# A change to a kernel

A Trainium2 kernel in raw Bass. Each change is traced through the code before it is run; then its result is given, and at the end why.

## The kernel

This version passes the check below. Parts that the changes do not touch are left out, as marked.

~~~python
from contextlib import ExitStack
import numpy as np
import concourse.bass as bass
from concourse import mybir
F32 = mybir.dt.float32
BF16 = mybir.dt.bfloat16
I32 = mybir.dt.int32
U32 = mybir.dt.uint32
ALU = mybir.AluOpType
ACT = mybir.ActivationFunctionType
AX = mybir.AxisListType
P = 128
JT = 4
GROUP = JT * P
# ... lines 15 to 21 stand in the diff
class Chain:
    def __init__(self, engine, sem, done):
        self.engine, self.sem, self.done, self.n = engine, sem, done, 0
    def link(self, instruction, wait=None):
        self.n += 1
        instruction.then_inc(self.sem, 1)
        if wait:
            wait(self.engine, self.sem, self.done + self.n)
        else:
            self.engine.wait_ge(self.sem, self.done + self.n)
def moe_gnn(nc, x, adj_t, epsilon, g_w1, vectors, g_w2, f_wg, f_bg, f_w1, f_w2, f_b2, out):
    T, D = x.shape
    H = g_w1.shape[1]
    E = f_wg.shape[1]
    NODES = adj_t.shape[1]
    C = H // P
    G = T // GROUP
    BPT = P // NODES
    KE = TOP_K * E
# ... lines 41 to 44 left out
    BLOCK = 2 * C * P + C + P
    OB1, OB2 = 2 * C * P, 2 * C * P + C
    NV = vectors.shape[0]
    GB1, GRW, GB2, FB1 = 0, C, 2 * C, 2 * C + 1
    assert D == P and C == 4 and BPT == 2 and G % 2 == 0 and TILES % 2 == 1 and HT == 2
    with ExitStack() as ctx:
        def sb(name, shape, dt=F32):
            return ctx.enter_context(nc.sbuf_tensor(name, shape, dt))
        def sem(name):
            return ctx.enter_context(nc.semaphore(name))
        rows = nc.dram_tensor("dispatched_rows", (DUMMY + SLOTS, ROW), F32).ap()
        ident = sb("ident", [P, P])
        eps_ident = sb("eps_ident", [P, P])
        ones = sb("ones", [P, P])
        ones_bf = sb("ones_bf", [P, P], BF16)
        before = sb("before", [P, P], BF16)
        neg_half = sb("neg_half", [P, JT])
        expert_no = sb("expert_no", [P, E])
        tile_no = sb("tile_no", [P, TILES])
        region_base = sb("region_base", [P, KE])
        token_no = sb("token_no", [P, JT], I32)
        pad_rows = sb("pad_rows", [P, HT, ROW])
        eps_col = sb("eps_col", [P, 1])
        bg_all = sb("bg_all", [P, E])
        w1g = sb("w1g", [P, H])
        w2g = sb("w2g", [P, C, P])
        wg = sb("wg", [P, E])
        vec_rows = sb("vec_rows", [NV, P])
        vec_cols = sb("vec_cols", [P, NV])
        experts = sb("experts", [P, E * BLOCK])
        xs = sb("xs", [P, G * JT, P])
        adj_blocks = sb("adj_blocks", [P, 2, JT, P])
        stats1 = sb("stats1", [P, JT, 6])
        stats2 = sb("stats2", [P, JT, 6])
        mv1 = sb("mv1", [P, JT, 2])
        mv2 = sb("mv2", [P, JT, 2])
        var1 = sb("var1", [P, JT])
        var2 = sb("var2", [P, JT])
# ... lines 83 to 89 stand in the diff
        mean_sq = sb("mean_sq", [P, JT])
        rrms = sb("rrms", [P, JT])
        rrms_diag = sb("rrms_diag", [P, JT, P])
        rrms_all = sb("rrms_all", [P, GROUP])
        normed = sb("normed", [P, C, GROUP])
        hidden = sb("hidden", [P, C, GROUP])
        gnn_t = sb("gnn_t", [P, GROUP])
        payload = sb("payload", [P, 2, JT, ROW])
        xn2_t = sb("xn2_t", [P, GROUP])
        logits = sb("logits", [P, JT, E])
        top_vals = sb("top_vals", [P, JT, 8])
        top_idx = sb("top_idx", [P, JT, 8], U32)
        top_no = sb("top_no", [P, JT, TOP_K])
        gap = sb("gap", [P, JT])
        half_tanh = sb("half_tanh", [P, JT])
        chosen = sb("chosen", [P, 2, JT * KE], BF16)
        next_row = sb("next_row", [P, KE])
        row_cand = sb("row_cand", [P, JT, KE])
        row_f = sb("row_f", [P, JT * TOP_K])
        row_idx = sb("row_idx", [P, 2, JT * TOP_K], I32)
# ... lines 110 to 116 left out
        passed = sb("passed", [P, TILES, E])
        skipped = sb("skipped", [P, TILES, E])
        tile_expert = sb("tile_expert", [P, TILES])
        tile_row = sb("tile_row", [P, TILES])
        over = sb("over", [P, TILES])
        expert_tab = sb("expert_tab", [P, NT], I32)
# ... lines 123 to 129 stand in the diff
        ps_h = ctx.enter_context(nc.psum_tensor("ps_h", [P, C, 512], F32))
        ps_a = ctx.enter_context(nc.psum_tensor("ps_a", [P, 512], F32))
        ps_b = ctx.enter_context(nc.psum_tensor("ps_b", [P, 512], F32))
        ps_c = ctx.enter_context(nc.psum_tensor("ps_c", [P, 512], F32))
        ps_d = ctx.enter_context(nc.psum_tensor("ps_d", [P, 512], F32))
        MS, LG, PR, TO = 0, 8, 64, 192
# ... lines 136 to 140 left out
        x_loaded = [sem(f"x_loaded{b}") for b in range(2)]
        adj_loaded = [sem(f"adj_loaded{b}") for b in range(2)]
        ln1_chain = sem("ln1_chain")
        var1_ready = sem("var1_ready")
        rstd1_ready = sem("rstd1_ready")
        xn_ready = sem("xn_ready")
# ... lines 147 to 152 stand in the diff
        ms_done = sem("ms_done")
        ms_ready = sem("ms_ready")
        rrms_ready = sem("rrms_ready")
        diag_ready = sem("diag_ready")
        spread_done = sem("spread_done")
        spread_copied = sem("spread_copied")
        normed_ready = sem("normed_ready")
        hidden_ready = sem("hidden_ready")
        gnn_done = sem("gnn_done")
        gnn_copied = sem("gnn_copied")
        gnn_turned = sem("gnn_turned")
        x2_ready = sem("x2_ready")
        x2_stored = sem("x2_stored")
        ln2_chain = sem("ln2_chain")
        var2_ready = sem("var2_ready")
        rstd2_ready = sem("rstd2_ready")
        xn2_ready = sem("xn2_ready")
        xn2_turned = sem("xn2_turned")
        xn2_copied = sem("xn2_copied")
        logits_done = sem("logits_done")
        gate_chain = sem("gate_chain")
        gap_ready = sem("gap_ready")
        tanh_ready = sem("tanh_ready")
        chosen_ready = sem("chosen_ready")
        prefix_done = sem("prefix_done")
        prefix_read = sem("prefix_read")
        row_chain = sem("row_chain")
        rows_ready = sem("rows_ready")
        dispatched = [sem(f"dispatched{b}") for b in range(2)]
# ... lines 182 to 185 left out
        slots_loaded = [sem(f"slots_loaded{r}") for r in range(RING)]
        slots_turned = sem("slots_turned")
        slots_copied = sem("slots_copied")
        block_ready = sem("block_ready")
        fh_done = sem("fh_done")
        gelu_ready = sem("gelu_ready")
        y_done = sem("y_done")
        y_chain = sem("y_chain")
        y_ready = sem("y_ready")
        added = [sem(f"added{r}") for r in range(RING)]
        def wait_apart(engine, semaphore, value):
            if not isinstance(value, int):
# ... lines 198 to 213 stand in the diff
                start = min(start + RING, last)
            for i in range(first, start):
                tile(i, i % RING)
            if last > start:
                with engine.Fori(0, (last - start) // RING) as turn_no:
                    for d in range(RING):
# ... lines 220 to 225 left out
        def _(sp):
            for dst, src in (
                (w1g[:], g_w1), (w2g[:], g_w2.rearrange("(c p) d -> p c d", p=P)),
                (wg[:], f_wg), (vec_rows[:], vectors),
                (eps_col[:], epsilon.to_broadcast([P, 1])), (bg_all[:], f_bg.to_broadcast([P, E])),
# ... lines 231 to 238 stand in the diff
                for h in range(BPT):
                    half = slice(h * NODES, (h + 1) * NODES)
                    sp.dma_start(adj_blocks[half, b, :, half],
                                 adj_view[h, :, bass.ds(t * JT, JT), :]).then_inc(adj_loaded[b], 16)
            load_x(0, 0)
            load_x(1, 1)
# ... lines 245 to 250 stand in the diff
                sp.dma_start(blk[:, H:2 * H].rearrange("p (c d) -> p c d", c=C),
                             f_w2[e].rearrange("(c p) d -> p c d", p=P)).then_inc(experts_loaded, 16)
# ... lines 253 to 263 stand in the diff
            steps(sp, step)
            sp.wait_ge(pool_consts, 3)
            sp.dma_start(rows[DUMMY:DUMMY + SLOTS, :].rearrange("(h p) c -> p h c", p=P),
                         pad_rows[:]).then_inc(padded, 16)
            sp.wait_ge(ends_ready, 1)
            for g in range(KE):
                end = sp.value_load(region_end[0:1, g:g + 1], min_val=0, max_val=DUMMY - SLOTS)
                sp.dma_start(rows[bass.ds(end, SLOTS), :].rearrange("(h p) c -> p h c", p=P),
                             pad_rows[:]).then_inc(padded, 16)
            def load_slots(i, r):
                if not isinstance(i, int) or i >= RING:
                    sp.wait_ge(added[r], 16 * HT // RING * (i - r))
                start = sp.value_load(row_tab[0:1, bass.ds(i, 1)], min_val=0, max_val=DUMMY)
                sp.dma_start(slot_rows[:, r, :, :],
                             rows[bass.ds(start, SLOTS), :].rearrange("(h p) c -> p h c", p=P)
                             ).then_inc(slots_loaded[r], 16)
            sp.wait_ge(tables_ready, 1)
            sp.wait_ge(padded, 16 * (KE + 1))
            for b in range(2):
                sp.wait_ge(dispatched[b], 16 * JT * TOP_K * (G // 2))
            tiles(sp, 0, RING, load_slots)
            tiles(sp, RING, NT, load_slots)
            sp.wait_ge(x2_stored, 16 * G)
            for r in range(RING):
                sp.wait_ge(added[r], 16 * HT * len(range(r, NT, RING)))
        @block.gpsimd
        def _(pool):
            pool.memset(adj_blocks[:], 0.0).then_inc(pool_consts, 1)
# ... lines 292 to 301 left out
            pool.iota(token_no[:], [[P, JT]], base=0, channel_multiplier=1)
            pool.iota(top_no[:, 0, 0:1], [[1, 1]], base=0, channel_multiplier=0,
                      allow_small_or_imprecise_dtypes=True).then_inc(pool_consts, 1)
            pool.wait_ge(pool_consts, 2)
            pool.memset(pad_rows[:, :, TOKEN:TOKEN + 1].bitcast(I32), T).then_inc(pool_consts, 1)
            pool.affine_select(out=ident[:], in_=ident[:], compare_op=ALU.not_equal, fill=1.0,
# ... lines 308 to 337 stand in the diff
                for h in range(HT):
                    pool.indirect_dma_start(
                        out, bass.IndirectOffsetOnAxis(slot_rows[:, r, h, TOKEN:TOKEN + 1].bitcast(I32), 0),
                        y_out[:, r, h, :], None, bounds_check=T - 1, oob_is_err=False,
                        compute_op=ALU.add).then_inc(added[r], 16)
            pool.wait_ge(x2_stored, 16 * G)
            tiles(pool, 0, TILES, add_tile)
            for r in range(RING):
                pool.wait_ge(added[r], 16 * HT * len(range(r, TILES, RING)))
            tiles(pool, TILES, NT, add_tile)
        @block.tensor
        def _(pe):
# ... lines 350 to 377 stand in the diff
                    for d in range(1, JT):
                        pe.matmul(ps_d[:, PR + d * KE:PR + W], ones_bf[:], ch[:, 0:W - d * KE],
                                  start=False, stop=(d == JT - 1))
                    for j in range(JT):
# ... lines 382 to 432 stand in the diff
                if not isinstance(i, int) or i >= 2:
                    pe.wait_ge(slots_copied, i - 1)
                for h in range(HT):
                    mm = pe.transpose((ps_a, ps_d)[r % 2][:, h * P:(h + 1) * P],
                                      slot_rows[:, r, h, 0:P], ident[:])
                mm.then_inc(slots_turned, 1)
            def layer1(i, r):
                b = r % 2
                pe.wait_ge(slots_copied, i + 1)
# ... lines 442 to 448 stand in the diff
            def layer2(i, r):
                b = r % 2
                y = (ps_b, ps_c)[b]
                pe.wait_ge(gelu_ready, C * i + C)
                if not isinstance(i, int) or i >= 2:
                    pe.wait_ge(y_chain, i - 1)
# ... lines 455 to 461 stand in the diff
                turn(i + 1, (r + 1) % RING)
                layer1(i, r)
                layer2(i - 1, (r - 1) % RING)
# ... lines 465 to 467 left out
            tiles(pe, 1, NT - 1, tile)
            layer1(NT - 1, (NT - 1) % RING)
            layer2(NT - 2, (NT - 2) % RING)
# ... lines 471 to 521 stand in the diff
                if not isinstance(i, int) or i >= 2:
                    act.wait_ge(fh_done, 2 * (i - 1))
                act.copy(slot_t[:, r % 2, :], (ps_a, ps_d)[r % 2][:, 0:SLOTS]).then_inc(slots_copied, 1)
            def gelu(i, r):
                b = r % 2
                if not isinstance(i, int) or i >= 2:
                    act.wait_ge(y_done, i - 1)
                for c in range(C):
# ... lines 530 to 536 stand in the diff
            copy_slots(0, 0)
            tiles(act, 0, NT - 1, tile)
            gelu(NT - 1, (NT - 1) % RING)
        @block.vector
        def _(dve):
# ... lines 542 to 544 left out
            dve.tensor_copy(vec_cols[:], ps_d[:, 0:NV]).then_inc(dve_consts, 1)
            dve.tensor_scalar(eps_ident[:], ident[:], eps_col[:, 0:1], None, ALU.mult).then_inc(dve_consts, 1)
# ... lines 547 to 552 left out
            def layer_norm_stats(source, stats, mv, var, chain):
                for j in range(JT):
                    m = dve.bn_stats(stats[:, j, :], source(j))
                chain.link(m, wait_apart)
                for j in range(JT):
# ... lines 558 to 689 stand in the diff
            chain.link(dve.tensor_copy(region_end[:], next_row[:]))
            dve.memset(zeros_e[:], 0.0).then_inc(ends_ready, 1)
            chain.link(dve.tensor_tensor(tiles_f[:], next_row[:], region_base[:], ALU.subtract))
            chain.link(dve.tensor_scalar(count_i[:], tiles_f[:], float(SLOTS - 1), None, ALU.add))
            chain.link(dve.tensor_scalar(tiles_i[:], count_i[:], SLOTS.bit_length() - 1, None,
# ... lines 695 to 701 left out
            for k in range(TOP_K):
# ... lines 703 to 716 left out
                chain.link(dve.scalar_tensor_tensor(tile_row[:], tile_row[:], float(k * E * REGION), over[:],
                                                    ALU.add, ALU.add))
                dve.tensor_scalar(expert_tab[:, tab], tile_expert[:], float(E - 1), float(BLOCK), ALU.min, ALU.mult)
                chain.link(dve.tensor_scalar(row_tab[:, tab], tile_row[:], float(DUMMY), None, ALU.min))
            dve.wait_ge(experts_loaded, 16 * 3 * E)
            dve.tensor_copy(experts[:].rearrange("p (e w) -> p e w", e=E)[:, :, OB1:OB1 + C],
                            vec_cols[:, FB1:FB1 + E * C].rearrange("p (e c) -> p e c", e=E)
# ... lines 724 to 739 stand in the diff
                    dve.wait_ge(added[r], 16 * HT // RING * (i - r))
                dve.tensor_tensor(y_out[:, r, :, :], y_bias[:, r, :, :],
                                  slot_rows[:, r, :, WEIGHT + k:WEIGHT + k + 1].to_broadcast([P, HT, P]),
                                  ALU.mult).then_inc(y_ready, 1)
# ... lines 744 to 755 left out
    E = L0_ffn_Wg.shape[1]
# ... lines 757 to 780 left out
~~~

## The check

Each version is built for the chip and then run in the instruction-level simulator with its race detector on. The run must end, and the outputs must be finite and agree with the reference within bounds. A version can fail by a data race, a semaphore race, a deadlock, NaN or inf, wrong values, a read of memory that it has not written, or a refusal by the build. The simulator fills memory that was never written with NaN and refuses most reads of bytes that still belong to an earlier tile.

## Change 1, to the kernel above

~~~diff
--- before.py
+++ after.py
@@ -15,7 +15,8 @@
 SLOTS = 256
 HT = SLOTS // P
 TOP_K = 2
-RING = 4
+RING = 8
+BLOCKS = 4
 LN_EPS = 1e-5
 RMS_EPS = 1e-6
 TOKEN, WEIGHT, ROW = P, P + 1, P + 3
@@ -83,7 +84,8 @@
         rstd1 = sb("rstd1", [P, JT])
         rstd2 = sb("rstd2", [P, JT])
         xn = sb("xn", [P, 2, JT, P])
-        agg = sb("agg", [P, GROUP])
+        agg = sb("agg", [P, 2, GROUP])
+        h_bias = sb("h_bias", [P, 2, C, GROUP])
         squares = sb("squares", [P, C, GROUP])
         sq_pair = sb("sq_pair", [P, 2, GROUP])
         sq_sum = sb("sq_sum", [P, GROUP])
@@ -123,7 +125,7 @@
         row_tab = sb("row_tab", [P, NT], I32)
         slot_rows = sb("slot_rows", [P, RING, HT, ROW])
         slot_t = sb("slot_t", [P, 2, SLOTS])
-        block_w = sb("block_w", [P, RING, BLOCK])
+        block_w = sb("block_w", [P, BLOCKS, BLOCK])
         gelu_t = sb("gelu_t", [P, 2, C, SLOTS])
         y_bias = sb("y_bias", [P, RING, HT, P])
         y_out = sb("y_out", [P, RING, HT, P])
@@ -147,6 +149,7 @@
         agg_done = sem("agg_done")
         agg_copied = sem("agg_copied")
         h_done = sem("h_done")
+        h_copied = sem("h_copied")
         squares_ready = sem("squares_ready")
         sq_chain = sem("sq_chain")
         sq_sum_ready = sem("sq_sum_ready")
@@ -198,16 +201,19 @@
                 value = engine.to_reg(value)
                 engine.wait_ge(pool_consts, 1)
             engine.wait_ge(semaphore, value)
-        def live(t, s):
+        def live(t):
             return not isinstance(t, int) or 0 <= t < G
         def steps(engine, step):
-            for s in range(4):
+            for s in range(-3, 4):
                 step(s, s % 2)
-            with engine.Fori(2, G // 2 - 1) as pair:
+            with engine.Fori(2, G // 2 - 2) as pair:
                 step(pair * 2, 0)
                 step(pair * 2 + 1, 1)
-            for s in range(G - 2, G + 2):
+            for s in range(G - 4, G + 2):
                 step(s, s % 2)
+        def after(engine, semaphore, value):
+            if not isinstance(value, int) or value >= 1:
+                engine.wait_ge(semaphore, value)
         def tiles(engine, first, last, tile):
             start = first + (last - first) % RING
             while start < min(RING + 1, last):
@@ -231,8 +237,7 @@
             ):
                 sp.dma_start(dst, src).then_inc(consts_loaded, 16)
             def load_x(t, b):
-                if not isinstance(t, int) or t >= 2:
-                    sp.wait_ge(x_loaded[b], 8 * (t - b))
+                after(sp, x_loaded[b], 8 * (t - b))
                 sp.dma_start(xs[:, bass.ds(t * JT, JT), :],
                              x_view[:, bass.ds(t * JT, JT), :]).then_inc(x_loaded[b], 16)
             def load_adj(t, b):
@@ -245,6 +250,8 @@
             sp.wait_ge(pool_consts, 1)
             load_adj(0, 0)
             load_adj(1, 1)
+            load_x(2, 0)
+            load_x(3, 1)
             for e in range(E):
                 blk = experts[:, e * BLOCK:(e + 1) * BLOCK]
                 sp.dma_start(blk[:, 0:H], f_w1[e]).then_inc(experts_loaded, 16)
@@ -253,11 +260,12 @@
                 sp.dma_start(blk[:, OB2:OB2 + P],
                              f_b2[e:e + 1, :].to_broadcast([P, P])).then_inc(experts_loaded, 16)
             def step(s, b):
-                if live(s + 2, s):
-                    load_x(s + 2, b)
-                    sp.wait_ge(agg_done, s + 1)
-                    load_adj(s + 2, b)
-                if live(s - 1, s):
+                if live(s + 4) and (not isinstance(s, int) or s >= -2):
+                    sp.wait_ge(agg_done, s + 3)
+                    load_adj(s + 4, b)
+                    if not isinstance(s, int) or s >= 0:
+                        load_x(s + 4, b)
+                if live(s - 1):
                     sp.wait_ge(x2_ready, s)
                     sp.dma_start(out_view[:, bass.ds((s - 1) * JT, JT), :],
                                  xs[:, bass.ds((s - 1) * JT, JT), :]).then_inc(x2_stored, 16)
@@ -308,30 +316,28 @@
                                base=0, pattern=[[-1, P]], channel_multiplier=1)
             pool.affine_select(out=before[:], in_=before[:], compare_op=ALU.is_ge, fill=1.0,
                                base=0, pattern=[[-1, P]], channel_multiplier=1).then_inc(pool_consts, 1)
-            def rsqrt1(t):
-                pool.wait_ge(var1_ready, t + 1)
-                if not isinstance(t, int) or t >= 1:
-                    pool.wait_ge(xn_ready, t)
-                pool.tensor_tensor(rstd1[:], var1[:], neg_half[:], ALU.pow).then_inc(rstd1_ready, 1)
             def step(s, b):
-                if live(s, s):
+                if live(s):
                     pool.wait_ge(ms_ready, s + 1)
+                    after(pool, diag_ready, s)
                     pool.tensor_tensor(rrms[:], mean_sq[:], neg_half[:],
                                        ALU.pow).then_inc(rrms_ready, 1)
-                if live(s - 1, s):
+                if live(s + 3):
+                    pool.wait_ge(var1_ready, s + 4)
+                    after(pool, xn_ready, s + 3)
+                    pool.tensor_tensor(rstd1[:], var1[:], neg_half[:],
+                                       ALU.pow).then_inc(rstd1_ready, 1)
+                if live(s - 1):
                     pool.wait_ge(var2_ready, s)
+                    after(pool, xn2_ready, s - 1)
                     pool.tensor_tensor(rstd2[:], var2[:], neg_half[:],
                                        ALU.pow).then_inc(rstd2_ready, 1)
-                if live(s + 2, s):
-                    rsqrt1(s + 2)
-                if live(s - 2, s):
+                if live(s - 2):
                     wait_apart(pool, rows_ready, s - 1)
                     for jk in range(JT * TOP_K):
                         pool.indirect_dma_start(
                             rows, bass.IndirectOffsetOnAxis(row_idx[:, b, jk:jk + 1], 0),
                             payload[:, b, jk // TOP_K, :], None).then_inc(dispatched[b], 16)
-            rsqrt1(0)
-            rsqrt1(1)
             steps(pool, step)
             def add_tile(i, r):
                 wait_apart(pool, y_ready, i + 1)
@@ -350,28 +356,33 @@
             pe.wait_ge(consts_loaded, 16 * 6)
             pe.wait_ge(pool_consts, 4)
             pe.transpose(ps_d[:, 0:NV], vec_rows[:], ident[0:NV, 0:NV]).then_inc(vecs_turned, 1)
-            def aggregate(t, b):
-                pe.wait_ge(adj_loaded[b], 16 * (t - b) + 32)
-                pe.wait_ge(xn_ready, t + 1)
-                if not isinstance(t, int) or t >= 1:
-                    pe.wait_ge(agg_copied, t)
-                if not isinstance(t, int) or t >= 2:
-                    pe.wait_ge(x2_ready, t - 1)
-                for j in range(JT):
-                    cols = ps_b[:, j * P:(j + 1) * P]
-                    pe.matmul(cols, xn[:, b, j, :], adj_blocks[:, b, j, :], start=True, stop=False)
-                    mm = pe.matmul(cols, xn[:, b, j, :], eps_ident[:], start=False, stop=True)
-                mm.then_inc(agg_done, 1)
             def step(s, b):
-                if live(s, s):
-                    pe.wait_ge(agg_copied, s + 1)
+                if live(s - 1):
+                    after(pe, x2_ready, s - 1)
                     for c in range(C):
-                        if not isinstance(s, int) or s >= 1:
-                            pe.wait_ge(normed_ready, C * (s - 1) + c + 1)
-                        pe.matmul(ps_h[:, c, :], w1g[:, c * P:(c + 1) * P], agg[:],
-                                  start=True, stop=True).then_inc(h_done, 1)
-                if live(s - 2, s):
+                        pe.wait_ge(hidden_ready, C * (s - 1) + c + 1)
+                        mm = pe.matmul(ps_a[:], w2g[:, c, :], hidden[:, c, :],
+                                       start=(c == 0), stop=(c == C - 1))
+                    mm.then_inc(gnn_done, 1)
+                if live(s):
+                    pe.wait_ge(sq_sum_ready, s + 1)
+                    after(pe, chosen_ready, s - 1)
+                    for j in range(JT):
+                        mm = pe.matmul(ps_d[:, MS + j:MS + j + 1], sq_sum[:, j * P:(j + 1) * P],
+                                       ones[:, 0:1], start=True, stop=True)
+                    mm.then_inc(ms_done, 1)
+                if live(s + 2):
+                    pe.wait_ge(adj_loaded[b], 16 * (s + 2 - b) + 32)
+                    pe.wait_ge(xn_ready, s + 3)
+                    after(pe, xn2_copied, s - 1)
+                    for j in range(JT):
+                        cols = ps_b[:, j * P:(j + 1) * P]
+                        pe.matmul(cols, xn[:, b, j, :], adj_blocks[:, b, j, :], start=True, stop=False)
+                        mm = pe.matmul(cols, xn[:, b, j, :], eps_ident[:], start=False, stop=True)
+                    mm.then_inc(agg_done, 1)
+                if live(s - 2):
                     pe.wait_ge(chosen_ready, s - 1)
+                    pe.wait_ge(ms_ready, min(s + 1, G) if isinstance(s, int) else s + 1)
                     ch = chosen[:, b, :]
                     W = JT * KE
                     pe.matmul(ps_d[:, PR:PR + W], before[:], ch, start=True, stop=False)
@@ -382,51 +393,36 @@
                         mm = pe.matmul(ps_d[:, TO:TO + KE], ones_bf[:], ch[:, j * KE:(j + 1) * KE],
                                        start=(j == 0), stop=(j == JT - 1))
                     mm.then_inc(prefix_done, 1)
-                if live(s - 1, s):
-                    if not isinstance(s, int) or s >= 2:
-                        pe.wait_ge(gnn_copied, s - 1)
-                    for c in range(C):
-                        pe.wait_ge(hidden_ready, C * (s - 1) + c + 1)
-                        mm = pe.matmul(ps_a[:], w2g[:, c, :], hidden[:, c, :],
-                                       start=(c == 0), stop=(c == C - 1))
-                    mm.then_inc(gnn_done, 1)
-                if live(s, s):
-                    pe.wait_ge(sq_sum_ready, s + 1)
-                    if not isinstance(s, int) or s >= 2:
-                        pe.wait_ge(prefix_read, s - 1)
-                    for j in range(JT):
-                        mm = pe.matmul(ps_d[:, MS + j:MS + j + 1], sq_sum[:, j * P:(j + 1) * P],
-                                       ones[:, 0:1], start=True, stop=True)
-                    mm.then_inc(ms_done, 1)
-                if live(s - 1, s):
+                if live(s - 1):
                     pe.wait_ge(gnn_copied, s)
-                    if not isinstance(s, int) or s + 1 <= G:
-                        pe.wait_ge(agg_copied, min(s + 1, G) if isinstance(s, int) else s + 1)
-                    for j in range(JT):
-                        mm = pe.transpose(ps_b[:, j * P:(j + 1) * P], gnn_t[:, j * P:(j + 1) * P], ident[:])
+                    for j in range(JT):
+                        mm = pe.transpose(ps_a[:, j * P:(j + 1) * P], gnn_t[:, j * P:(j + 1) * P], ident[:])
                     mm.then_inc(gnn_turned, 1)
-                if live(s, s):
+                if live(s):
                     pe.wait_ge(diag_ready, s + 1)
-                    if not isinstance(s, int) or s >= 2:
-                        pe.wait_ge(xn2_copied, s - 1)
+                    after(pe, spread_copied, s)
                     pe.matmul(ps_c[:], ones[:], rrms_diag[:].rearrange("p j n -> p (j n)"),
                               start=True, stop=True).then_inc(spread_done, 1)
-                if live(s + 1, s):
-                    aggregate(s + 1, 1 - b)
-                if live(s - 1, s):
+                if live(s + 1):
+                    pe.wait_ge(agg_copied, s + 2)
+                    for c in range(C):
+                        after(pe, squares_ready, C * s + c + 1)
+                        pe.matmul(ps_h[:, c, :], w1g[:, c * P:(c + 1) * P], agg[:, 1 - b, :],
+                                  start=True, stop=True).then_inc(h_done, 1)
+                if live(s - 1):
                     pe.wait_ge(xn2_ready, s)
-                    pe.wait_ge(spread_copied, min(s + 1, G) if isinstance(s, int) else s + 1)
-                    for j in range(JT):
-                        mm = pe.transpose(ps_c[:, j * P:(j + 1) * P], payload[:, 1 - b, j, 0:P], ident[:])
+                    pe.wait_ge(agg_copied, min(s + 3, G) if isinstance(s, int) else s + 3)
+                    for j in range(JT):
+                        mm = pe.transpose(ps_b[:, j * P:(j + 1) * P], payload[:, 1 - b, j, 0:P], ident[:])
                     mm.then_inc(xn2_turned, 1)
                     pe.wait_ge(xn2_copied, s)
                     pe.wait_ge(ms_ready, min(s + 1, G) if isinstance(s, int) else s + 1)
+                    after(pe, prefix_read, s - 1)
                     for j in range(JT):
                         mm = pe.matmul(ps_d[:, LG + j * E:LG + (j + 1) * E], xn2_t[:, j * P:(j + 1) * P],
                                        wg[:], start=True, stop=True)
                     mm.then_inc(logits_done, 1)
             pe.wait_ge(dve_consts, 3)
-            aggregate(0, 0)
             steps(pe, step)
             def turn(i, r):
                 pe.wait_ge(slots_loaded[r], 16 // RING * (i - r) + 16)
@@ -442,7 +438,7 @@
                 pe.wait_ge(block_ready, i + 1)
                 for c in range(C):
                     mm = pe.matmul(ps_h[:, 2 * b + c // 2, (c % 2) * SLOTS:(c % 2 + 1) * SLOTS],
-                                   block_w[:, r, c * P:(c + 1) * P], slot_t[:, b, :],
+                                   block_w[:, r % BLOCKS, c * P:(c + 1) * P], slot_t[:, b, :],
                                    start=True, stop=True)
                     if c % 2:
                         mm.then_inc(fh_done, 1)
@@ -455,7 +451,7 @@
                 for h in range(HT):
                     for c in range(C):
                         mm = pe.matmul(y[:, h * P:(h + 1) * P], gelu_t[:, b, c, h * P:(h + 1) * P],
-                                       block_w[:, r, H + c * P:H + (c + 1) * P],
+                                       block_w[:, r % BLOCKS, H + c * P:H + (c + 1) * P],
                                        start=(c == 0), stop=(c == C - 1))
                 mm.then_inc(y_done, 1)
             def tile(i, r):
@@ -471,51 +467,53 @@
             layer2(NT - 1, (NT - 1) % RING)
         @block.scalar
         def _(act):
-            def copy_agg(t):
-                act.wait_ge(agg_done, t + 1)
-                if not isinstance(t, int) or t >= 1:
-                    act.wait_ge(h_done, C * t)
-                act.copy(agg[:], ps_b[:]).then_inc(agg_copied, 1)
             def step(s, b):
-                if live(s, s):
-                    if not isinstance(s, int) or s >= 1:
-                        act.wait_ge(sq_sum_ready, s)
-                    for c in range(C):
-                        act.wait_ge(h_done, C * s + c + 1)
-                        act.activation(squares[:, c, :], ps_h[:, c, :], ACT.Square,
-                                       bias=vec_cols[:, GB1 + c:GB1 + c + 1]).then_inc(squares_ready, 1)
-                if live(s - 1, s):
+                if live(s - 2):
+                    act.wait_ge(gap_ready, s - 1)
+                    after(act, rows_ready, s - 2)
+                    act.activation(half_tanh[:], gap[:], ACT.Tanh, scale=0.5).then_inc(tanh_ready, 1)
+                if live(s - 1):
                     act.wait_ge(gnn_done, s)
-                    if not isinstance(s, int) or s >= 2:
-                        act.wait_ge(gnn_turned, s - 1)
+                    after(act, gnn_turned, s - 1)
                     act.activation(gnn_t[:], ps_a[:], ACT.Identity,
                                    bias=vec_cols[:, GB2:GB2 + 1]).then_inc(gnn_copied, 1)
-                if live(s, s):
+                if live(s + 2):
+                    act.wait_ge(agg_done, s + 3)
+                    after(act, h_done, C * (s + 1))
+                    act.copy(agg[:, b, :], ps_b[:]).then_inc(agg_copied, 1)
+                if live(s):
                     act.wait_ge(spread_done, s + 1)
-                    if not isinstance(s, int) or s >= 1:
-                        act.wait_ge(normed_ready, C * s)
+                    after(act, normed_ready, C * s)
                     act.copy(rrms_all[:], ps_c[:]).then_inc(spread_copied, 1)
-                if live(s + 1, s):
-                    copy_agg(s + 1)
-                if live(s - 1, s):
+                def hidden_chunk(c):
+                    act.wait_ge(h_done, C * (s + 1) + c + 1)
+                    if c == 0:
+                        after(act, normed_ready, C * s)
+                        after(act, sq_sum_ready, s + 1)
+                    act.activation(h_bias[:, 1 - b, c, :], ps_h[:, c, :], ACT.Identity,
+                                   bias=vec_cols[:, GB1 + c:GB1 + c + 1]).then_inc(h_copied, 1)
+                    act.activation(squares[:, c, :], ps_h[:, c, :], ACT.Square,
+                                   bias=vec_cols[:, GB1 + c:GB1 + c + 1]).then_inc(squares_ready, 1)
+                def silu_chunk(c):
+                    act.wait_ge(normed_ready, C * s + c + 1)
+                    if c == 0:
+                        after(act, gnn_done, s)
+                    act.activation(hidden[:, c, :], normed[:, c, :], ACT.Silu,
+                                   scale=vec_cols[:, GRW + c:GRW + c + 1]).then_inc(hidden_ready, 1)
+                for work, group, c in (
+                    (hidden_chunk, s + 1, 0), (hidden_chunk, s + 1, 1), (silu_chunk, s, 0),
+                    (hidden_chunk, s + 1, 2), (silu_chunk, s, 1), (hidden_chunk, s + 1, 3),
+                ):
+                    if live(group):
+                        work(c)
+                if live(s - 1):
                     act.wait_ge(xn2_turned, s)
-                    if not isinstance(s, int) or s >= 2:
-                        act.wait_ge(logits_done, s - 1)
-                    act.copy(xn2_t[:], ps_c[:]).then_inc(xn2_copied, 1)
-                if live(s, s):
-                    if not isinstance(s, int) or s >= 1:
-                        act.wait_ge(gnn_done, s)
-                    for c in range(C):
-                        act.wait_ge(normed_ready, C * s + c + 1)
-                        act.activation(hidden[:, c, :], normed[:, c, :], ACT.Silu,
-                                       scale=vec_cols[:, GRW + c:GRW + c + 1]).then_inc(hidden_ready, 1)
-                if live(s - 1, s):
-                    act.wait_ge(gap_ready, s)
-                    if not isinstance(s, int) or s >= 2:
-                        act.wait_ge(rows_ready, s - 1)
-                    act.activation(half_tanh[:], gap[:], ACT.Tanh, scale=0.5).then_inc(tanh_ready, 1)
+                    after(act, logits_done, s - 1)
+                    act.copy(xn2_t[:], ps_b[:]).then_inc(xn2_copied, 1)
+                if live(s):
+                    silu_chunk(2)
+                    silu_chunk(3)
             act.wait_ge(dve_consts, 3)
-            copy_agg(0)
             steps(act, step)
             def copy_slots(i, r):
                 act.wait_ge(slots_turned, i + 1)
@@ -530,7 +528,7 @@
                     act.wait_ge(fh_done, 2 * i + c // 2 + 1)
                     act.activation(gelu_t[:, b, c, :],
                                    ps_h[:, 2 * b + c // 2, (c % 2) * SLOTS:(c % 2 + 1) * SLOTS], ACT.Gelu,
-                                   bias=block_w[:, r, OB1 + c:OB1 + c + 1]).then_inc(gelu_ready, 1)
+                                   bias=block_w[:, r % BLOCKS, OB1 + c:OB1 + c + 1]).then_inc(gelu_ready, 1)
             def tile(i, r):
                 copy_slots(i + 1, (r + 1) % RING)
                 gelu(i, r)
@@ -558,132 +556,115 @@
                     m = dve.bn_aggr(mv[:, j, :], stats[:, j, :])
                 chain.link(m)
                 return dve.tensor_scalar(var[:], mv[:, :, 1], LN_EPS, None, ALU.add)
-            def ln1_stats(t, b):
-                wait_apart(dve, x_loaded[b], 8 * (t - b) + 16)
-                if not isinstance(t, int) or t >= 1:
-                    dve.wait_ge(rstd1_ready, t)
-                layer_norm_stats(lambda j: xs[:, bass.ds(t * JT + j, 1), :].rearrange("p a d -> p (a d)"),
-                                 stats1, mv1, var1, Chain(dve, ln1_chain, t * 2)).then_inc(var1_ready, 1)
-            def ln1_apply(t, b):
-                dve.wait_ge(rstd1_ready, t + 1)
-                if not isinstance(t, int) or t >= 2:
-                    dve.wait_ge(agg_done, t - 1)
-                for j in range(JT):
-                    m = dve.tensor_scalar(xn[:, b, j, :],
-                                          xs[:, bass.ds(t * JT + j, 1), :].rearrange("p a d -> p (a d)"),
-                                          mv1[:, j, 0:1], rstd1[:, j:j + 1], ALU.subtract, ALU.mult)
-                m.then_inc(xn_ready, 1)
-            def gate(t, b):
-                chain = Chain(dve, gate_chain, t * 4)
-                dve.wait_ge(logits_done, t + 1)
-                chain.link(dve.tensor_tensor(
-                    logits[:], ps_d[:, LG:LG + JT * E].rearrange("p (j e) -> p j e", j=JT),
-                    bg_all[:].rearrange("p (a e) -> p a e", a=1).to_broadcast([P, JT, E]), ALU.add), wait_apart)
-                for j in range(JT):
-                    m = dve.max(top_vals[:, j, :], logits[:, j, :])
-                chain.link(m, wait_apart)
-                for j in range(JT):
-                    m = dve.max_index(top_idx[:, j, :], top_vals[:, j, :], logits[:, j, :])
-                if not isinstance(t, int) or t >= 1:
-                    dve.wait_ge(tanh_ready, t)
-                dve.tensor_tensor(gap[:], top_vals[:, :, 0], top_vals[:, :, 1],
-                                  ALU.subtract).then_inc(gap_ready, 1)
-                chain.link(m)
-                chain.link(dve.tensor_copy(top_no[:], top_idx[:, :, 0:TOP_K]))
-                if not isinstance(t, int) or t >= 2:
-                    dve.wait_ge(prefix_done, t - 1)
-                for k in range(TOP_K):
-                    m = dve.tensor_tensor(
-                        chosen[:, b, :].rearrange("p (j k e) -> p j k e", j=JT, k=TOP_K)[:, :, k, :],
-                        top_no[:, :, k:k + 1].to_broadcast([P, JT, E]),
-                        expert_no[:].rearrange("p (a e) -> p a e", a=1).to_broadcast([P, JT, E]),
-                        ALU.is_equal)
-                m.then_inc(chosen_ready, 1)
-            def place(t, b):
-                chain = Chain(dve, row_chain, t * 4)
-                dve.wait_ge(prefix_done, t + 1)
-                chain.link(dve.tensor_tensor(
-                    row_cand[:], ps_d[:, PR:PR + JT * KE].rearrange("p (j g) -> p j g", j=JT),
-                    next_row[:].rearrange("p (a g) -> p a g", a=1).to_broadcast([P, JT, KE]), ALU.add))
-                dve.tensor_tensor(next_row[:], next_row[:], ps_d[:, TO:TO + KE],
-                                  ALU.add).then_inc(prefix_read, 1)
-                chain.link(dve.tensor_tensor(
-                    row_cand[:], row_cand[:], chosen[:, b, :].rearrange("p (j g) -> p j g", j=JT), ALU.mult))
-                chain.link(dve.tensor_reduce(
-                    row_f[:], row_cand[:].rearrange("p j (k e) -> p (j k) e", k=TOP_K), AX.X, ALU.add))
-                dve.wait_ge(tanh_ready, t + 1)
-                for k in range(TOP_K):
-                    dve.tensor_scalar(payload[:, b, :, WEIGHT + k], half_tanh[:], 0.5 - k, 0.5,
-                                      ALU.mult, ALU.add)
-                dve.tensor_copy(payload[:, b, :, TOKEN].bitcast(I32), token_no[:])
-                chain.link(dve.tensor_copy(row_idx[:, b, :], row_f[:]))
-                dve.tensor_scalar(token_no[:], token_no[:], float(GROUP), None, ALU.add).then_inc(rows_ready, 1)
+            def rows_of(t, j):
+                return xs[:, bass.ds(t * JT + j, 1), :].rearrange("p a d -> p (a d)")
             def step(s, b):
-                if live(s - 2, s):
-                    place(s - 2, b)
-                if live(s, s):
+                if live(s):
                     dve.wait_ge(squares_ready, C * s + C)
-                    chain = Chain(dve, sq_chain, s * 1)
+                    chain = Chain(dve, sq_chain, s)
                     chain.link(dve.tensor_tensor(sq_pair[:], squares[:, 0:2, :], squares[:, 2:4, :], ALU.add))
-                    if not isinstance(s, int) or s >= 1:
-                        dve.wait_ge(ms_done, s)
+                    after(dve, ms_done, s)
                     dve.tensor_tensor(sq_sum[:], sq_pair[:, 0, :], sq_pair[:, 1, :],
                                       ALU.add).then_inc(sq_sum_ready, 1)
-                if live(s - 1, s):
-                    dve.wait_ge(gnn_turned, s)
-                    x2 = xs[:, bass.ds((s - 1) * JT, JT), :]
-                    dve.tensor_tensor(x2, x2, ps_b[:].rearrange("p (j d) -> p j d", j=JT),
-                                      ALU.add).then_inc(x2_ready, 1)
-                if live(s, s):
+                if live(s - 2):
+                    chain = Chain(dve, gate_chain, (s - 2) * 4)
+                    dve.wait_ge(logits_done, s - 1)
+                    chain.link(dve.tensor_tensor(
+                        logits[:], ps_d[:, LG:LG + JT * E].rearrange("p (j e) -> p j e", j=JT),
+                        bg_all[:].rearrange("p (a e) -> p a e", a=1).to_broadcast([P, JT, E]), ALU.add),
+                        wait_apart)
+                    for j in range(JT):
+                        m = dve.max(top_vals[:, j, :], logits[:, j, :])
+                    chain.link(m, wait_apart)
+                    for j in range(JT):
+                        m = dve.max_index(top_idx[:, j, :], top_vals[:, j, :], logits[:, j, :])
+                    after(dve, tanh_ready, s - 2)
+                    dve.tensor_tensor(gap[:], top_vals[:, :, 0], top_vals[:, :, 1],
+                                      ALU.subtract).then_inc(gap_ready, 1)
+                    chain.link(m)
+                    chain.link(dve.tensor_copy(top_no[:], top_idx[:, :, 0:TOP_K]))
+                    after(dve, prefix_done, s - 3)
+                    for k in range(TOP_K):
+                        m = dve.tensor_tensor(
+                            chosen[:, b, :].rearrange("p (j k e) -> p j k e", j=JT, k=TOP_K)[:, :, k, :],
+                            top_no[:, :, k:k + 1].to_broadcast([P, JT, E]),
+                            expert_no[:].rearrange("p (a e) -> p a e", a=1).to_broadcast([P, JT, E]),
+                            ALU.is_equal)
+                    m.then_inc(chosen_ready, 1)
+                if live(s):
                     dve.wait_ge(ms_done, s + 1)
-                    if not isinstance(s, int) or s >= 1:
-                        dve.wait_ge(rrms_ready, s)
+                    after(dve, rrms_ready, s)
                     dve.tensor_scalar(mean_sq[:], ps_d[:, MS:MS + JT], 1.0 / H, RMS_EPS,
                                       ALU.mult, ALU.add).then_inc(ms_ready, 1)
-                if live(s - 1, s):
-                    wait_apart(dve, x2_ready, s)
-                    if not isinstance(s, int) or s >= 2:
-                        dve.wait_ge(rstd2_ready, s - 1)
-                    layer_norm_stats(
-                        lambda j: xs[:, bass.ds((s - 1) * JT + j, 1), :].rearrange("p a d -> p (a d)"),
-                        stats2, mv2, var2, Chain(dve, ln2_chain, (s - 1) * 2)).then_inc(var2_ready, 1)
-                if live(s, s):
+                if live(s + 3):
+                    wait_apart(dve, x_loaded[1 - b], 8 * (s + 3 - (1 - b)) + 16)
+                    after(dve, rstd1_ready, s + 3)
+                    layer_norm_stats(lambda j: rows_of(s + 3, j), stats1, mv1, var1,
+                                     Chain(dve, ln1_chain, (s + 3) * 2)).then_inc(var1_ready, 1)
+                if live(s):
                     dve.wait_ge(rrms_ready, s + 1)
-                    if not isinstance(s, int) or s >= 1:
-                        dve.wait_ge(spread_done, s)
+                    after(dve, spread_done, s)
                     dve.tensor_tensor(
                         rrms_diag[:], ident[:].rearrange("p (a n) -> p a n", a=1).to_broadcast([P, JT, P]),
                         rrms[:].rearrange("p (j a) -> p j a", a=1).to_broadcast([P, JT, P]),
                         ALU.mult).then_inc(diag_ready, 1)
-                if live(s + 2, s):
-                    ln1_stats(s + 2, b)
-                if live(s - 1, s):
+                if live(s - 2):
+                    chain = Chain(dve, row_chain, (s - 2) * 4)
+                    dve.wait_ge(prefix_done, s - 1)
+                    chain.link(dve.tensor_tensor(
+                        row_cand[:], ps_d[:, PR:PR + JT * KE].rearrange("p (j g) -> p j g", j=JT),
+                        next_row[:].rearrange("p (a g) -> p a g", a=1).to_broadcast([P, JT, KE]), ALU.add))
+                    dve.tensor_tensor(next_row[:], next_row[:], ps_d[:, TO:TO + KE],
+                                      ALU.add).then_inc(prefix_read, 1)
+                    chain.link(dve.tensor_tensor(
+                        row_cand[:], row_cand[:], chosen[:, b, :].rearrange("p (j g) -> p j g", j=JT),
+                        ALU.mult))
+                    chain.link(dve.tensor_reduce(
+                        row_f[:], row_cand[:].rearrange("p j (k e) -> p (j k) e", k=TOP_K), AX.X, ALU.add))
+                    dve.wait_ge(tanh_ready, s - 1)
+                    for k in range(TOP_K):
+                        dve.tensor_scalar(payload[:, b, :, WEIGHT + k], half_tanh[:], 0.5 - k, 0.5,
+                                          ALU.mult, ALU.add)
+                    dve.tensor_copy(payload[:, b, :, TOKEN].bitcast(I32), token_no[:])
+                    chain.link(dve.tensor_copy(row_idx[:, b, :], row_f[:]))
+                    dve.tensor_scalar(token_no[:], token_no[:], float(GROUP), None,
+                                      ALU.add).then_inc(rows_ready, 1)
+                if live(s - 1):
+                    dve.wait_ge(gnn_turned, s)
+                    x2 = xs[:, bass.ds((s - 1) * JT, JT), :]
+                    dve.tensor_tensor(x2, x2, ps_a[:].rearrange("p (j d) -> p j d", j=JT),
+                                      ALU.add).then_inc(x2_ready, 1)
+                    wait_apart(dve, x2_ready, s)
+                    after(dve, rstd2_ready, s - 1)
+                    layer_norm_stats(lambda j: rows_of(s - 1, j), stats2, mv2, var2,
+                                     Chain(dve, ln2_chain, (s - 1) * 2)).then_inc(var2_ready, 1)
+                def normed_chunk(c):
+                    dve.tensor_tensor(normed[:, c, :], h_bias[:, b, c, :], rrms_all[:],
+                                      ALU.mult).then_inc(normed_ready, 1)
+                if live(s):
+                    dve.wait_ge(h_copied, C * s + C)
+                    dve.wait_ge(spread_copied, s + 1)
+                    after(dve, hidden_ready, C * s)
+                    normed_chunk(0)
+                    normed_chunk(1)
+                if live(s - 1):
                     dve.wait_ge(rstd2_ready, s)
-                    if not isinstance(s, int) or s >= 3:
-                        dve.wait_ge(dispatched[1 - b], (s - 2 + b) * (8 * JT * TOP_K) if not isinstance(s, int)
-                                    else 16 * JT * TOP_K * ((s - 2 + b) // 2))
-                    for j in range(JT):
-                        m = dve.tensor_scalar(payload[:, 1 - b, j, 0:P],
-                                              xs[:, bass.ds((s - 1) * JT + j, 1), :].rearrange("p a d -> p (a d)"),
+                    after(dve, dispatched[1 - b], 8 * JT * TOP_K * (s - 2 + b))
+                    for j in range(JT):
+                        m = dve.tensor_scalar(payload[:, 1 - b, j, 0:P], rows_of(s - 1, j),
                                               mv2[:, j, 0:1], rstd2[:, j:j + 1], ALU.subtract, ALU.mult)
                     m.then_inc(xn2_ready, 1)
-                if live(s, s):
-                    dve.wait_ge(spread_copied, s + 1)
-                    if not isinstance(s, int) or s >= 1:
-                        dve.wait_ge(hidden_ready, C * s)
-                    for c in range(C):
-                        dve.scalar_tensor_tensor(normed[:, c, :], ps_h[:, c, :],
-                                                 vec_cols[:, GB1 + c:GB1 + c + 1], rrms_all[:],
-                                                 ALU.add, ALU.mult).then_inc(normed_ready, 1)
-                if live(s + 2, s):
-                    ln1_apply(s + 2, b)
-                if live(s - 1, s):
-                    gate(s - 1, 1 - b)
+                if live(s):
+                    normed_chunk(2)
+                    normed_chunk(3)
+                if live(s + 3):
+                    dve.wait_ge(rstd1_ready, s + 4)
+                    after(dve, agg_done, s + 2)
+                    for j in range(JT):
+                        m = dve.tensor_scalar(xn[:, 1 - b, j, :], rows_of(s + 3, j),
+                                              mv1[:, j, 0:1], rstd1[:, j:j + 1], ALU.subtract, ALU.mult)
+                    m.then_inc(xn_ready, 1)
             dve.wait_ge(dve_consts, 3)
-            ln1_stats(0, 0)
-            ln1_apply(0, 0)
-            ln1_stats(1, 1)
-            ln1_apply(1, 1)
             steps(dve, step)
             chain = Chain(dve, table_chain, 0)
             dve.wait_ge(rows_ready, G)
@@ -724,16 +705,15 @@
                             ).then_inc(tables_ready, 1)
             dve.wait_ge(tables_ready, 1)
             def copy_block(i, r):
-                if not isinstance(i, int) or i >= RING:
-                    dve.wait_ge(y_done, i - RING + 1)
+                after(dve, y_done, i - BLOCKS + 1)
                 at = dve.value_load(expert_tab[0:1, bass.ds(i, 1)], min_val=0, max_val=(E - 1) * BLOCK)
-                dve.tensor_copy(block_w[:, r, :], experts[:, bass.ds(at, BLOCK)]).then_inc(block_ready, 1)
+                dve.tensor_copy(block_w[:, r % BLOCKS, :], experts[:, bass.ds(at, BLOCK)]).then_inc(block_ready, 1)
             def finish(i, r, k):
                 y = (ps_b, ps_c)[r % 2]
                 dve.wait_ge(y_done, i + 1)
                 dve.tensor_tensor(
                     y_bias[:, r, :, :], y[:, 0:SLOTS].rearrange("p (h d) -> p h d", h=HT),
-                    block_w[:, r, OB2:OB2 + P].rearrange("p (a d) -> p a d", a=1).to_broadcast([P, HT, P]),
+                    block_w[:, r % BLOCKS, OB2:OB2 + P].rearrange("p (a d) -> p a d", a=1).to_broadcast([P, HT, P]),
                     ALU.add).then_inc(y_chain, 1)
                 dve.wait_ge(y_chain, i + 1)
                 if not isinstance(i, int) or i >= RING:
~~~

### Trace

1. Hunks in order.
- Constants: `RING` 4→8, new `BLOCKS = 4`.
- SBUF: `agg` becomes two slots, `h_bias` is new, `block_w` is sized by `BLOCKS`.
- Semaphore `h_copied` is new.
- `live(t)`, `steps` from -3 with a shorter `Fori`, and the helper `after`.
- SP: x groups 2 and 3 are loaded early, then adj and x four groups ahead.
- Pool: three rsqrts reordered, `diag_ready` and `xn2_ready` waits added.
- PE: the step is reordered. Aggregation of group s+2 goes to `ps_b`, turned gnn to `ps_a`, turned xn2 to `ps_b`.
- ACT: `h_bias` copies, interleaved squares and Silu.
- DVE: gate moves to group s-2, `normed` reads `h_bias`.
- Experts: `r % BLOCKS`.

2. Step coverage. The static head is s=-3..3, `Fori(2, G//2-2)` gives s=4..G-5, and the tail is G-4..G+1. The last symbolic `s + 4` is G-1, so every `live` that is true for a symbolic s is honest. The parities -3→1, -2→0, -1→1 match. No step is lost or doubled.

3. SP counts. `load_x(2, 0)` waits 8*2=16, which is one load. `load_x(4, 0)` waits 32, which is two. `load_adj(2)` at s=-2 waits `agg_done` 1, group 0 being the last reader of slot 0. PE then waits 16*2+32=64, two pairs of DMAs. At s=G-5 the last adj is G-1. The counts agree, and each new load starts after its semaphore's earlier increments arrived.

4. Can the engines block each other? Middle step s:
- DVE's `sq_sum` needs squares of group s from ACT step s-1. The gate needs `logits_done` s-1 from PE step s-1.
- PE's MS needs both of those. `ms_done` frees `mean_sq`, Pool gives `rrms`, and diag follows.
- PE aggregation needs `xn_ready` s+3 from DVE step s-1 and `xn2_copied` s-1 from ACT step s-1. Prefix follows, then the turn, which needs `gnn_copied`, which needs `gnn_done` at the head of PE's step.
- ACT copies agg, then spread. DVE's `normed` chunks 0 and 1 free Silu 0 and 1. DVE's xn2 precedes `normed` 2 and 3, as ACT's xn2 copy precedes Silu 2 and 3.
- PE's xn2 turn needs `agg_copied` s+3, done earlier in ACT's step.
No cycle appears.

5. Slot reuse in SBUF. `agg[:, b]` for group s+2 is written after `h_done` C*(s+1), the reads of group s. `h_bias[:, 1 - b]` for group s+1 is written after `normed_ready` C*s, the reads of group s-1. `squares` waits `sq_sum_ready` s+1. `xn[:, 1 - b]` for s+3 waits `agg_done` s+2. The payload wait 8*JT*TOP_K*(s-2+b) gives 0 at s=1 and 2, and 8*8*2=128 at s=3 (b=1), one group of 8 DMAs at 16. All covered. `h_bias` is written under its own name, with `h_copied` C*s+C waited before the first read.

6. `ps_a` and `ps_d`. gnn of group s-1 overwrites `ps_a` after `x2_ready` s-1, the DVE read of group s-2. The turn waits `gnn_copied`. On `ps_d`, MS waits `chosen_ready` s-1, and on DVE that stands after the place reads of step s-1. Prefix waits `ms_ready`, and logits wait `ms_ready` and `prefix_read`. At s=1 `chosen_ready` 0 is skipped, yet PE passed `diag_ready` 1 in step 0, after DVE's MS read. Closed.

7. In the group steps `ps_b` has a writer pair on PE (aggregation, xn2 turn) and one reader, ACT. The removed `aggregate` held `pe.wait_ge(agg_copied, t)`. The new block holds `adj_loaded`, `xn_ready` and `after(pe, xn2_copied, s - 1)`. What keeps group s+2 off the bank until group s+1 is copied? In a middle step PE's xn2 turn of step s-1 waited `agg_copied` s+2. At s=0, group 2 follows `sq_sum_ready` 1. That needs group 0's squares, which ACT issues in step -1 after copying group 1. At s=1 `sq_sum_ready` 2 does the same for group 2. Covered.

8. The same question at s=-1, aggregation of group 1. At s=-2 PE runs only aggregation of group 0, into all four 128-column parts of `ps_b`. At s=-1 `live(-2)`, `live(-1)` and `live(-3)` are false, so the next PE instructions are the waits for group 1:
- `adj_loaded[1]` ≥ 16*(1-1)+32 = 32, from the upfront `load_adj(1, 1)`;
- `xn_ready` ≥ 2;
- `xn2_copied` ≥ -2, which `after` drops.
The wait `agg_copied` s+2 = 1 stands in the h block, after this aggregation.

9. Could `xn_ready` 2 imply the copy? DVE issues it in step -2. There `x_loaded[1]`, `rstd1_ready` 1 and 2, and `agg_done` 0 (dropped) are waited. Pool behind `rstd1_ready` 2 waits `var1_ready` 2 and `xn_ready` 1. No ACT increment is in that chain. SP's adj load 1 has none either. ACT's `act.copy(agg[:, b, :], ps_b[:])` of group 0 waits only `agg_done` 1, and its completion is signalled on `agg_copied`, unread by PE before group 1. So PE's `start=True` write of group 1 and ACT's read of group 0 in the same bank are unordered. The Trainium skill says that a TensorE write and a ScalarE read in one bank and quadrant at once is a collision, to be guarded by semaphore.

10. Expert phase. With RING 8, `16 // RING * 8` is 16 and `16 * HT // RING * 8` is 32, whole loads and adds. `r % BLOCKS` equals i mod 4 since 4 divides 8. `after(dve, y_done, i - BLOCKS + 1)` starts at i=4 with 1. Growth in SBUF is about 30 KiB, while G and E are not printed, so no total can be formed.

11. Weighing. Steady-state ordering, counts and slots hold. One hole stands in the prologue: group 1's aggregation over `ps_b` with nothing ordering it behind group 0's copy. By time the copy may well finish first, since DVE still computes group 1's statistics, so values would likely be right. A detector that goes by ordering would report it early in the run. The forecast is a data race on `ps_b`. The remaining chance rests on the detector judging only actual overlap.

Verdict before the run: it fails with a data race (chance of passing: 20 in 100).

### Result

The version failed with a data race.

~~~text
PsumBankConflict: PSUM bank conflict (core 0): Activation READ(ps_b) and the earlier PE WRITE(ps_b) both use PSUM bank 5, partitions 0-31, and nothing orders them: the earlier instruction is PE instruction #17 and engine Activation is only synchronized with PE instructions through #9.
Prior Instruction I-1604 :  PE Matmult out=[dt.float32@ps_b_set+384:[[512, 128], [1, 128]]] in=[dt.float32@eps_ident_set:[[128, 128], [1, 128]], dt.float32@xn_set+896:[[1024, 128], [1, 128]]] start_tensor_calc=False stop_tensor_calc=True tile_size=(128, 128) tile_position=(0, 0)  update:S[agg_done]++1
Current Instruction I-2798 : ACT TensorCopy wait:S[agg_done]>=1 out=[dt.float32@agg_set:[[1024, 128], [1, 512]]] in=[dt.float32@ps_b_set:[[512, 128], [1, 512]]]  update:S[agg_copied]++1
~~~

## Trying a fix

Step 9 found it. PE #17 is the transpose (#1), group 0's eight matmuls (#2-#9) and the last of group 1's eight (`ps_b`+384, `xn` slot 1). ACT's `agg_done`>=1 covers #9 only. The aggregation block must wait `agg_copied` itself, as the removed `aggregate` did.

~~~diff
--- before.py
+++ after.py
@@ -376,4 +376,5 @@
                     pe.wait_ge(xn_ready, s + 3)
                     after(pe, xn2_copied, s - 1)
+                    after(pe, agg_copied, s + 2)
                     for j in range(JT):
                         cols = ps_b[:, j * P:(j + 1) * P]
~~~

At s=-2 the value is 0 and is dropped; at s=-1 it is 1, group 0's copy, which ACT issues in step -2 without needing PE's later work. In middle steps PE's xn2 turn of step s-1 already waited for s+2, so no cycle is added. No memory is added. The remaining risk is a later fault in the reordered steps or expert phase that this early stop hid. Chance of passing: 82 in 100.

The patched version passed the check.

The pass confirms that ordering the aggregation behind `agg_copied` ends the conflict; the patched version was not run on a chip. The patch cures the fault. It gives up only the unsafe overlap of a write with the copy still reading `ps_b`. Later steps were already ordered, so the same wait at s=-1 alone would also do.

## Why change 1 failed

What decides the case is that two engines' accesses to one PSUM bank and quadrant must be ordered; this comes from the message and from the Trainium skill's PSUM page. Before the change, `pe.wait_ge(agg_copied, t)` in `aggregate` supplied that order. On a chip the overlap raises an error and mostly gives wrong data; if the write lands first, ACT likely copies group 1's sums as group 0's. Neither was run.

The trace in hindsight. The forecast was right, and by the real cause. Steps 8 and 9 decided it. Recounting the loop bounds, semaphore values and the roughly 30 KiB of growth finds them correct. Step 11's "may well finish first" and "values would likely be right" were guesses that no ordering in the code supports, and in the simulator the write of group 1 came before ACT's read of group 0. The result settles the doubt whether the detector reports this pair. The SBUF total, which step 10 left open because of unprinted sizes, is still not known as a number, but the patched version builds with the same buffers. No second fault showed.

To carry over. When a software pipeline is deepened and a bank's reuse wait is moved behind the write or left to a chain through later stages, run the prologue steps by hand. The waits of stages that are not yet live drop out there, and the chain may not exist for the second group.
